# Second block: storing and reloading the transposed projections, and moving the layer weight split from GpSimd to VectorE

A Trainium2 kernel in raw Bass, reviewed for correctness before it was run.

## The reference

~~~python
import numpy as np
import jax
import jax.numpy as jnp
def _softmax(x, axis=-1):
    return jax.nn.softmax(x, axis=axis)
def _gelu(x):
    return jax.nn.gelu(x, approximate=True)
def _silu(x):
    return jax.nn.silu(x)
def _sigmoid(x):
    return jax.nn.sigmoid(x)
def _layernorm(x, axis=-1, eps=1e-05):
    m = jnp.mean(x, axis=axis, keepdims=True)
    v = jnp.var(x, axis=axis, keepdims=True)
    return (x - m) / jnp.sqrt(v + eps)
def _scatter_add(tgt, idx, src, axis=0):
    return tgt.at[idx].add(src)
def _segment_sum(src, seg, n):
    return jax.ops.segment_sum(src, seg, n)
kernel_name = 'mk_adj_preln_d2_adj_r2_3d5ef0'
def setup_inputs(seed: int=0):
    np.random.seed(seed)
    _w = jnp.asarray
    def _rec_inputs():
        import jax
        import jax.numpy as jnp
        _gk = jax.random.key(seed)
        x = -0.0005963 + 1.001 * jax.random.normal(jax.random.fold_in(_gk, 1), (3327, 256), jnp.float32)
        _a = jax.random.bernoulli(jax.random.fold_in(_gk, 2), 0.00240457, (3327, 3327))
        _af = _a.astype(jnp.float32)
        adj = _af
        return (x, adj)
    x, adj = _rec_inputs()
    def _L0_gnn_setup():
        import jax, jax.numpy as jnp
        import numpy as np
        N = 3072
        D_IN = 256
        D_OUT = 256
        DENSITY = 0.005
        key = jax.random.key(seed)
        ks = jax.random.split(key, 12)
        x = jax.random.normal(ks[0], (N, D_IN), dtype=jnp.float32)
        adj_a = (jax.random.uniform(ks[1], (N, N)) < DENSITY).astype(jnp.float32)
        adj_b = (jax.random.uniform(ks[2], (N, N)) < DENSITY).astype(jnp.float32)
        W_sa = jax.random.normal(ks[3], (D_IN, D_OUT), dtype=jnp.float32) * (1.414 / np.sqrt(D_IN + D_OUT))
        a_sa = jax.random.normal(ks[4], (1, 2 * D_OUT), dtype=jnp.float32) * (1.414 / np.sqrt(1 + 2 * D_OUT))
        stdv = 1.0 / np.sqrt(D_OUT)
        W_gcnb = jax.random.uniform(ks[5], (D_IN, D_OUT), minval=-stdv, maxval=stdv, dtype=jnp.float32)
        b_gcnb = jax.random.uniform(ks[6], (D_OUT,), minval=-stdv, maxval=stdv, dtype=jnp.float32)
        s = 1.0 / np.sqrt(2 * D_IN)
        Wa = jax.random.uniform(ks[7], (1, 2 * D_IN), minval=-s, maxval=s, dtype=jnp.float32)
        ba = jax.random.uniform(ks[8], (1,), minval=-s, maxval=s, dtype=jnp.float32)
        Wb = jax.random.uniform(ks[9], (1, 2 * D_IN), minval=-s, maxval=s, dtype=jnp.float32)
        bb = jax.random.uniform(ks[10], (1,), minval=-s, maxval=s, dtype=jnp.float32)
        return {'x': x, 'adj_a': adj_a, 'adj_b': adj_b, 'W_sa': W_sa, 'a_sa': a_sa, 'W_gcnb': W_gcnb, 'b_gcnb': b_gcnb, 'Wa': Wa, 'ba': ba, 'Wb': Wb, 'bb': bb}
    _L0_gnn_all = _L0_gnn_setup()
    _L0_gnn_in = {k: v for k, v in _L0_gnn_all.items() if k in ('W_sa', 'a_sa', 'W_gcnb', 'b_gcnb', 'Wa', 'ba', 'Wb', 'bb')}
    del _L0_gnn_all
    def _L1_gnn_setup():
        import jax, jax.numpy as jnp
        import numpy as np
        N = 4096
        D = 256
        L = 2
        NEG_SLOPE = 0.01
        def _gat_layer(x, W, adj):
            proj = x @ W
            Wh, Ws = jnp.split(proj, 2, axis=-1)
            scores = Wh @ Ws.T
            a = jax.nn.softmax(scores, axis=-1) * adj
            out = a @ Wh
            out = out + x
            return jax.nn.leaky_relu(out, NEG_SLOPE)
        key = jax.random.key(seed)
        k1, k2, k3 = jax.random.split(key, 3)
        inputs = jax.random.normal(k1, (N, D), dtype=jnp.float32)
        adj = jax.random.randint(k2, (N, N), 0, 2).astype(jnp.float32)
        W_stack = jax.random.normal(k3, (L, D, 2 * D), dtype=jnp.float32) * (1.0 / np.sqrt(D))
        return {'inputs': inputs, 'adj': adj, 'W_stack': W_stack}
    _L1_gnn_all = _L1_gnn_setup()
    _L1_gnn_in = {k: v for k, v in _L1_gnn_all.items() if k in ('W_stack',)}
    del _L1_gnn_all
    return {'x': x, 'adj': adj, 'L0_gnn_W_sa': _L0_gnn_in['W_sa'], 'L0_gnn_a_sa': _L0_gnn_in['a_sa'], 'L0_gnn_W_gcnb': _L0_gnn_in['W_gcnb'], 'L0_gnn_b_gcnb': _L0_gnn_in['b_gcnb'], 'L0_gnn_Wa': _L0_gnn_in['Wa'], 'L0_gnn_ba': _L0_gnn_in['ba'], 'L0_gnn_Wb': _L0_gnn_in['Wb'], 'L0_gnn_bb': _L0_gnn_in['bb'], 'L1_gnn_W_stack': _L1_gnn_in['W_stack']}
def reference(x, adj, L0_gnn_W_sa, L0_gnn_a_sa, L0_gnn_W_gcnb, L0_gnn_b_gcnb, L0_gnn_Wa, L0_gnn_ba, L0_gnn_Wb, L0_gnn_bb, L1_gnn_W_stack):
    import jax
    import jax.numpy as jnp
    def _L0_gnn_ref(x, adj_a, adj_b, W_sa, a_sa, W_gcnb, b_gcnb, Wa, ba, Wb, bb):
        import jax, jax.numpy as jnp
        import numpy as np
        N = 3072
        D_IN = 256
        D_OUT = 256
        DENSITY = 0.005
        type_sum_a = adj_a @ x
        type_sum_b = adj_b @ x
        attn_a = jax.nn.sigmoid(jnp.concatenate([type_sum_a, x], axis=1) @ Wa.T + ba)
        attn_b = jax.nn.sigmoid(jnp.concatenate([type_sum_b, x], axis=1) @ Wb.T + bb)
        h = x @ W_sa
        Hd = h.shape[1]
        s_left = h @ a_sa[0, :Hd]
        s_right = h @ a_sa[0, Hd:]
        scores = s_left[:, None] + s_right[None, :]
        e = jnp.where(adj_a != 0, jnp.exp(-jax.nn.leaky_relu(scores, 0.01)), 0.0)
        attn = e / (jnp.sum(e, axis=1, keepdims=True) + 1e-05)
        x_a = attn @ h
        x_b = adj_b @ (x @ W_gcnb) + b_gcnb
        return jax.nn.sigmoid(attn_a * x_a + attn_b * x_b)
    def _L1_gnn_ref(inputs, adj, W_stack):
        import jax, jax.numpy as jnp
        import numpy as np
        N = 4096
        D = 256
        L = 2
        NEG_SLOPE = 0.01
        def _gat_layer(x, W, adj):
            proj = x @ W
            Wh, Ws = jnp.split(proj, 2, axis=-1)
            scores = Wh @ Ws.T
            a = jax.nn.softmax(scores, axis=-1) * adj
            out = a @ Wh
            out = out + x
            return jax.nn.leaky_relu(out, NEG_SLOPE)
        x = inputs
        for l in range(W_stack.shape[0]):
            x = _gat_layer(x, W_stack[l], adj)
        return x
    h = jnp.maximum(_layernorm(x, axis=-1), 0.0)
    x = x + _L0_gnn_ref(h, adj, adj, L0_gnn_W_sa, L0_gnn_a_sa, L0_gnn_W_gcnb, L0_gnn_b_gcnb, L0_gnn_Wa, L0_gnn_ba, L0_gnn_Wb, L0_gnn_bb)
    h = jnp.maximum(_layernorm(x, axis=-1), 0.0)
    x = x + _L1_gnn_ref(h, adj, L1_gnn_W_stack)
    return x
_drawn_inputs = setup_inputs
def setup_inputs(seed=0):
    import zlib
    import numpy as np
    out = dict(_drawn_inputs(seed))
    spreads = {}
    factors = {'L0_gnn_a_sa': 8.0, 'L0_gnn_b_gcnb': 8.0, 'L0_gnn_Wa': 4.345, 'L1_gnn_W_stack': 3.669}
    for name, (base, spread) in spreads.items():
        noise = np.random.default_rng([zlib.crc32(name.encode()), seed]).standard_normal(out[name].shape)
        drawn = base * np.exp(spread * noise) if base else spread * noise
        out[name] = jnp.asarray(drawn.astype(out[name].dtype))
    for name, factor in factors.items():
        out[name] = (out[name] * factor).astype(out[name].dtype)
    return out
~~~

## The kernel before

This version passed the check below.

Parts that the change does not touch are left out, as marked.

~~~python
from contextlib import ExitStack
import concourse.bass as bass
from concourse import mybir
F32 = mybir.dt.float32
F32R = mybir.dt.float32r
U8 = mybir.dt.uint8
ALU = mybir.AluOpType
ACT = mybir.ActivationFunctionType
AX = mybir.AxisListType.X
P = 128
N = 3327
T = (N + P - 1) // P
NP = T * P
D = 256
K = D // P
PAIRS = T // 2
LAYERS = 2
SLOPE = 0.01
EPS_LN = 1e-5
EPS_DEN = 1e-5
GX = D + 2
HX = D + 4
WC = GX + HX + 2
X_PARTS = [(0, 8), (8, 16), (16, 22), (22, T)]
UNITS = T // 2
PART_J = [(0, 16), (16, T)]
C = 512
CHUNKS = (N + C - 1) // C
WIDTH = [C] * (CHUNKS - 1) + [NP - C * (CHUNKS - 1)]
REAL = [C] * (CHUNKS - 1) + [N - C * (CHUNKS - 1)]
BODY = 2 * CHUNKS
WHT_STORES = ((PAIRS + 1) // 2, PAIRS // 2)
BACK = [(0, 7), (7, PAIRS), (PAIRS, PAIRS + 7), (PAIRS + 7, T)]
LEAD = 14
def ring(slots, last=()):
    def build(steps):
        whole = (steps - len(last)) if last else steps
        return [i % slots for i in range(whole)] + list(last)
    return build
def before(slots, i):
    n = len(slots)
    j = i - 1
    while slots[j % n] != slots[i]:
        j -= 1
    return j
STAGE = ring(6, [3])(UNITS)
WORK1 = ring(5)(UNITS)
HALF1 = ring(3, [1])(UNITS)
SBANK = ring(5)(BODY)
TBANK = ring(2)(BODY)
WORK2 = ring(5)(BODY)
HALF2 = ring(3)(BODY)
ORDER = "S0 W5 T0 S1 W6 T1 S2 S3 T2 W0 S4 T3 W1 S5 T4 W2 S6 T5 W3 T6 W4".split()
ORDER0 = "S0 S1 S2 S3 T0 T1 T2 W0 S4 T3 W1 S5 T4 W2 S6 T5 W3 T6 W4".split()
EVACUATE = {0: (1,), 1: (2, 3), 2: (4,), 3: (5,), 4: (6,)}
def two_graph_blocks(nc, xt, adjt, wx, rows, wst, out):
    ctx = ExitStack()
    with ctx:
        def sb(name, shape, dt):
            return ctx.enter_context(nc.sbuf_tensor(name, shape, dt))
        def sem(name):
            return ctx.enter_context(nc.semaphore(name))
        adj8_d = nc.dram_tensor("adj8_scratch", [PAIRS, P, T, 2 * P], U8).ap()
        whT_d = nc.dram_tensor("whT_scratch", [T, P, 2 * K * P], F32).ap()
        x1_d = nc.dram_tensor("x1_scratch", [T, P, D], F32).ap()
        X = sb("X", [P, T, D], F32)
        RA = sb("RA", [P, T, 516], F32R)
        RB = sb("RB", [P, T * 516], F32R)
        G = RB[:, :].rearrange("p (t c) -> p t c", t=T)
        WsT = RB[:, 0:2 * K * NP].rearrange("p (s k n) -> p s k n", s=2, k=K)
        ROW = sb("ROW", [P, 2, NP], F32)
        SLB = ROW[:, 0, :]
        STG = ROW[:, 1, 0:6 * C].rearrange("p (s c) -> p s c", s=6)
        WRAW0 = ROW[:, 1, 0:2 * WC].rearrange("p (k c) -> p k c", k=K)
        AROW = ROW[:, 1, 2 * WC:2 * WC + 2 * D]
        WRAW1 = ROW[:, 0, 0:K * 2 * D].rearrange("p (k c) -> p k c", k=K)
        AF = sb("AF", [P, 5, C], F32)
        HN = AF[:, 4, :].rearrange("p (h c) -> p h c", h=2)
        FR = sb("FR", [P, 9, C], F32R)
        AH, AL, RR = 0, 3, 6
        HT = [FR[:, 2 * b:2 * b + 2, :].rearrange("p s (k n) -> p s k n", k=K) for b in range(2)]
        WHS = [FR[:, 4 + 2 * b:6 + 2 * b, :].rearrange("p h (s d n) -> p h s d n", s=2, d=K) for b in range(2)]
        WSL = FR[:, 8, :].rearrange("p (s k c) -> p s k c", s=2, k=K)
        A8 = sb("A8", [P, T, 2 * P], U8)
        WX = sb("WX", [P, 2, K, WC], F32R)
        PEB = sb("PEB", [P, 2, GX], F32)
        PAB = sb("PAB", [P, 2, GX], F32)
        BIAS = sb("BIAS", [P, GX], F32)
        IDN = sb("IDN", [P, P], F32)
        MV = sb("MV", [P, T, 2], F32)
        BN = sb("BN", [P, 2, 6], F32)
        LNT = sb("LNT", [P, 6, T], F32)
        RSTD, NMR = LNT[:, 4, :], LNT[:, 5, :]
        XA = sb("XA", [P, T, 2], F32)
        SR = sb("SR", [P, T], F32)
        COL = sb("COL", [P, 48], F32)
        WV = COL[:, 0:4].rearrange("p (s k) -> p s k", s=2)
        ZZ = COL[:, 4:8].rearrange("p (h c) -> p h c", h=2)
        SG = COL[:, 8:12].rearrange("p (h c) -> p h c", h=2)
        DN = COL[:, 12:14]
        CA = COL[:, 14:16]
        MX = COL[:, 16:16 + CHUNKS]
        SM = COL[:, 24:40].rearrange("p (h c) -> p h c", h=2)
        NMX = COL[:, 40:42]
        DEN = COL[:, 42:43]
        RIN = COL[:, 43:44]
        AG = COL[:, 44:48].rearrange("p (h c) -> p h c", h=2)
        PS = ctx.enter_context(nc.psum_tensor("PS", [P, 8, C], F32))
# ... lines 109 to 111 left out
        ident0 = sem("ident0")
        ident = sem("ident")
        stat0 = sem("stat0")
        stat = sem("stat")
        stat2 = sem("stat2")
        stat3 = sem("stat3")
        wv_step = sem("wv_step")
        w_ready = sem("w_ready")
        ln_in = sem("ln_in")
        ln_sqrt = sem("ln_sqrt")
# ... lines 122 to 158 left out
        x1_stored = sem("x1_stored")
        x_ready = sem("x_ready")
        w1_in = sem("w1_in")
        w1_hi = sem("w1_hi")
        w1_ready = sem("w1_ready")
        hn1_done = sem("hn1_done")
        tp1_done = sem("tp1_done")
        hthi1_done = sem("hthi1_done")
        htlo1_done = sem("htlo1_done")
        ws_mm = sem("ws_mm")
        wt_mm = sem("wt_mm")
        wh_mm = sem("wh_mm")
        wshi_done = sem("wshi_done")
        wslo_done = sem("wslo_done")
        wthi_done = sem("wthi_done")
        wtlo_done = sem("wtlo_done")
        whhi_done = sem("whhi_done")
        whlo_done = sem("whlo_done")
        whT_stored = [sem(f"whT_stored{b}") for b in range(2)]
        whT_full = [sem(f"whT_full{i}") for i in range(2)]
        adj8_full = [sem(f"adj8_full{i}") for i in range(2)]
        pad_zero = sem("pad_zero")
        sc_done = sem("sc_done")
        ev_done = sem("ev_done")
        max_done = sem("max_done")
        p_done = sem("p_done")
        t_done = sem("t_done")
        m_done = sem("m_done")
        ahi_done = sem("ahi_done")
        alo_done = sem("alo_done")
        av_done = sem("av_done")
        sum_step = sem("sum_step")
        rin_done = sem("rin_done")
        right_done = sem("right_done")
        o_read = sem("o_read")
        res_done = sem("res_done")
        x1_back = [sem(f"x1_back{i}") for i in range(len(BACK))]
# ... lines 196 to 203 left out
        def _(sp):
            for b in range(2):
                sp.sem_inc(whT_stored[b], 16)
            sp.dma_start(BIAS[:, :], rows[:, 2 * D:2 * D + GX]).then_inc(const_in, 16)
            sp.dma_start(AROW, rows[:, 0:2 * D]).then_inc(w_in, 16)
            sp.dma_start(WRAW0[:, :, 0:GX + D + 2], wx).then_inc(w_in, 16)
            for i, (t0, t1) in enumerate(X_PARTS):
                sp.dma_start(X[:, t0:t1, :], xt[:, t0:t1, :]).then_inc(x_in[i], 16)
            sp.wait_ge(w_ready, 2)
            def load_unit(pr, u, first):
                b, n = before(STAGE, u), STAGE[:u].count(STAGE[u])
                if not (first and n == 0):
                    read = sp.to_reg(pr * UNITS + (LEAD + b + 1))
                    stored = sp.to_reg(pr * (16 * stage_uses[STAGE[u]]) + 16 * n)
                    sp.wait_ge(w_ready, 2)
                    sp.wait_ge(adjr_done, read)
                    sp.wait_ge(masked, read)
                    sp.wait_ge(bytes_out[STAGE[u]], stored)
                sp.dma_start(STG[:, STAGE[u], :],
                             adjt[bass.ds(pr, 1), :, 2 * u:2 * u + 2, :].rearrange("o p j i -> p (o j i)"))\
                    .then_inc(stage_full[STAGE[u]], 16)
            for u in range(UNITS):
                load_unit(0, u, True)
            with sp.Fori(1, PAIRS) as pr:
                for u in range(UNITS):
                    load_unit(pr, u, False)
            sp.wait_ge(s_done, PAIRS * UNITS)
            for i in range(6):
                sp.wait_ge(bytes_out[i], 16 * PAIRS * stage_uses[i])
            def store_whT(layer, pr, b):
                reached = sp.to_reg(layer * PAIRS + pr + (1 + LEAD))
                sp.wait_ge(w_ready, 2)
                sp.wait_ge(wtlo_done, reached)
                sp.dma_start(whT_d[bass.ds(2 * pr, 2), :, :].rearrange("t p f -> p t f"),
                             FR[:, 4 + 2 * b:6 + 2 * b, :].bitcast(F32)).then_inc(whT_stored[b], 16)
            with sp.Fori(0, LAYERS) as layer:
                reached = sp.to_reg(layer * (PAIRS * BODY) + (LEAD - CHUNKS))
                sp.wait_ge(w_ready, 2)
                sp.wait_ge(t_done, reached)
                sp.dma_start(WRAW1, wst[bass.ds(layer, 1), :, :, :].rearrange("o p k c -> p (o k) c"))\
                  .then_inc(w1_in, 16)
                with sp.Fori(0, (PAIRS - 1) // 2) as half:
                    for j in range(2):
                        store_whT(layer, half * 2 + j, j)
                store_whT(layer, PAIRS - 1, 0)
                for b in range(2):
                    reached = sp.to_reg(layer * (16 * WHT_STORES[b]) + (16 * WHT_STORES[b] + 16))
                    sp.wait_ge(w_ready, 2)
                    sp.wait_ge(whT_stored[b], reached)
                with sp.Fori(0, PAIRS) as pr:
                    for h in range(2):
                        reached = sp.to_reg(layer * (PAIRS * BODY) + pr * BODY + (LEAD + CHUNKS * (h - 1)))
                        sp.wait_ge(w_ready, 2)
                        sp.wait_ge(sc_done, reached)
                        sp.dma_start(FR[:, RR + h, :].bitcast(F32),
                                     whT_d[bass.ds(2 * pr + h, 1), :, :].rearrange("o p f -> p (o f)"))\
                          .then_inc(whT_full[h], 16)
                    for g, (j0, j1) in enumerate(PART_J):
                        reached = sp.to_reg(layer * (PAIRS * BODY) + pr * BODY
                                            + (LEAD - CHUNKS + (j1 * P + C - 1) // C))
                        sp.wait_ge(w_ready, 2)
                        sp.wait_ge(m_done, reached)
                        sp.dma_start(A8[:, j0:j1, :],
                                     adj8_d[bass.ds(pr, 1), :, j0:j1, :].rearrange("o p j i -> p (o j) i"))\
                          .then_inc(adj8_full[g], 16)
            back = ROW[:, :, :].rearrange("p h (t d) -> p (h t) d", d=D)
            for i, (t0, t1) in enumerate(BACK):
                chunks = -(-t1 * D // C) if t1 <= PAIRS else CHUNKS + -(-(t1 - PAIRS) * D // C)
                sp.wait_ge(t_done, LEAD + LAYERS * PAIRS * BODY - BODY + chunks)
                sp.dma_start(back[:, t0:t1, :], x1_d[t0:t1, :, :].rearrange("t p d -> p t d"))\
                  .then_inc(x1_back[i], 16)
            full = T - 1
            for i, (t0, t1) in enumerate(BACK):
                t1 = min(t1, full)
                sp.wait_ge((early_out, late_out)[i // 2], i % 2 + 1)
                sp.dma_start(out[t0 * P:t1 * P, :].rearrange("(t p) d -> p t d", p=P), X[:, t0:t1, :])\
                  .then_inc(out_stored, 16)
            sp.dma_start(out[full * P:N, :], X[0:N - full * P, full, :]).then_inc(out_stored, 16)
            sp.wait_ge(out_stored, 16 * len(BACK) + 16)
            sp.wait_ge(x1_stored, 16 * PAIRS)
        @block.gpsimd
        def _(pool):
            pool.sem_inc(alo_done, LEAD)
            nc.gpsimd.memset(IDN[:, :], 0.0).then_inc(ident0, 1)
            nc.gpsimd.memset(RA[:, :, D:D + 1].bitcast(F32), 1.0).then_inc(ones_set, 1)
            nc.gpsimd.memset(RA[:, :, D + 1:D + 2].bitcast(F32), 0.0).then_inc(ones_set, 1)
            pool.wait_ge(ident0, 1)
            nc.gpsimd.affine_select(out=IDN[:, :], in_=IDN[:, :], compare_op=ALU.not_equal, fill=1.0,
                                    base=0, pattern=[[-1, P]], channel_multiplier=1).then_inc(ident, 1)
            with pool.Fori(0, PAIRS) as pr:
                for u in range(UNITS):
                    s = WORK1[u]
                    reached = pool.to_reg(pr * UNITS + (LEAD + before(WORK1, u) + 1))
                    left = pool.to_reg(pr + (1 + LEAD))
                    pool.wait_ge(ident, 1)
                    if u == 0:
                        pool.wait_ge(slb_done, left)
                    if u == 4:
                        pool.wait_ge(tp_done, PAIRS + LEAD)
                    pool.wait_ge(h2lo_done, 2 * u + (2 + LEAD))
                    pool.wait_ge(lo_done, reached)
                    nc.gpsimd.tensor_tensor(
                        AF[:, s, :].rearrange("p (j i) -> p j i", j=2),
                        SLB[:, bass.ds(pr * 256, 256)].unsqueeze(1).broadcast_to([P, 2, 256]),
                        SR[:, 2 * u:2 * u + 2].unsqueeze(2).broadcast_to([P, 2, 256]),
                        ALU.add).then_inc(s_done, 1)
                    landed = pool.to_reg(staged(pr, u))
                    pool.wait_ge(ident, 1)
                    pool.wait_ge(stage_full[STAGE[u]], landed)
                    pool.wait_ge(ident, 1)
                    pool.dma_start(adj8_d[bass.ds(pr, 1), :, 2 * u:2 * u + 2, :].rearrange("o p j i -> p (o j i)"),
                                   STG[:, STAGE[u], :]).then_inc(bytes_out[STAGE[u]], 16)
            pool.wait_ge(lo_done, PAIRS * UNITS + LEAD)
            with pool.Fori(0, LAYERS) as layer:
                landed = pool.to_reg(layer * 16 + 16)
                pool.wait_ge(ident, 1)
                pool.wait_ge(w1_in, landed)
                nc.gpsimd.tensor_copy(WX[:, 0, :, 0:2 * D], WRAW1).then_inc(w1_hi, 1)
                pool.wait_ge(w1_hi, layer + 1)
                nc.gpsimd.tensor_tensor(WX[:, 1, :, 0:2 * D], WRAW1, WX[:, 0, :, 0:2 * D].bitcast(F32),
                                        ALU.subtract).then_inc(w1_ready, 1)
                with pool.Fori(0, PAIRS) as pr:
                    pool.wait_ge(x_ready, layer * T + pr * 2 + 2)
                    pool.wait_ge(tp1_done, layer * PAIRS + pr + LEAD)
                    reached = pool.to_reg(layer * (PAIRS * BODY) + LEAD)
                    pool.wait_ge(ident, 1)
                    pool.wait_ge(av_done, reached)
                    nc.gpsimd.tensor_copy(HN, X[:, bass.ds(2 * pr, 2), :]).then_inc(hn1_done, 1)
                with pool.Fori(0, PAIRS) as pr:
                    for c in range(BODY):
                        w = WIDTH[c % CHUNKS]
                        pool.wait_ge(ahi_done, layer * (PAIRS * BODY) + pr * BODY + (c + 1))
                        nc.gpsimd.tensor_tensor(FR[:, AL + HALF2[c], 0:w], AF[:, WORK2[c], 0:w],
                                                FR[:, AH + HALF2[c], 0:w].bitcast(F32), ALU.subtract)\
                          .then_inc(alo_done, 1)
            back = ROW[:, :, :].rearrange("p h (t d) -> p (h t) d", d=D)
            for i, (t0, t1) in enumerate(BACK[:2]):
                pool.wait_ge(x_ready, LAYERS * T + t1)
                pool.wait_ge(x1_back[i], 16)
                nc.gpsimd.tensor_tensor(X[:, t0:t1, :], X[:, t0:t1, :], back[:, t0:t1, :], ALU.add)\
                  .then_inc(early_out, 1)
        @block.scalar
        def _(act):
# ... lines 347 to 378 left out
            normalise(1)
            with act.Fori(0, (PAIRS - 3) // 2) as half:
                p2 = half * 2
                for j in range(2):
                    transposed_high(p2 + (j + 1), (j + 1) % 2)
# ... lines 384 to 395 left out
            def high1(pr, u):
# ... lines 397 to 402 left out
                act.wait_ge(masked, pr * UNITS + (LEAD + u + 1))
                nc.scalar.activation(FR[:, AH + HALF1[i], :], AF[:, WORK1[i], :], ACT.Copy).then_inc(hi_done, 1)
            def post_copy(pr):
                for h in range(2):
# ... lines 407 to 468 left out
            units_act(0, False, True)
            with act.Fori(1, PAIRS - 1) as pr:
                units_act(pr, True, True)
            units_act(PAIRS - 1, True, False, True)
# ... lines 473 to 483 left out
                normalise2(pr)
            post_store(PAIRS - 1)
            roots(2, T - 2, T)
            act.wait_ge(ln_done, 3)
            act.wait_ge(x1_stored, 16 * PAIRS)
            normalise2(PAIRS - 1)
            def transposed_high2(base, pr, b):
                act.wait_ge(tp1_done, base + (pr + 1) + LEAD)
                if not isinstance(pr, int):
                    act.wait_ge(wh_mm, base + (pr - 1) + LEAD)
                nc.scalar.activation(HT[b][:, 0, :, :], PS[:, 7, :].rearrange("p (k n) -> p k n", k=K),
                                     ACT.Copy).then_inc(hthi1_done, 1)
            def outputs_high2(base, layer, pr, b):
                act.wait_ge(ws_mm, base + (pr + 1))
                nc.scalar.activation(WsT[:, 0, :, bass.ds(pr * 256, 256)],
                                     PS[:, 0, :].rearrange("p (k n) -> p k n", k=K), ACT.Copy)\
                  .then_inc(wshi_done, 1)
                act.wait_ge(wt_mm, base + (pr + 1))
                act.wait_ge(whT_stored[b], layer * (16 * WHT_STORES[b]) + (pr - b) * 8 + 16)
                nc.scalar.activation(WHS[b][:, :, 0, :, :],
                                     PS[:, 1, :].rearrange("p (d h n) -> p h d n", d=K, h=2), ACT.Copy)\
                  .then_inc(wthi_done, 1)
                act.wait_ge(wh_mm, base + (pr + 1) + LEAD)
                nc.scalar.activation(RA[:, bass.ds(2 * pr, 2), 0:D],
                                     PS[:, 2, :].rearrange("p (h c) -> p h c", h=2), ACT.Copy)\
                  .then_inc(whhi_done, 1)
            def exps(tile, h, parts):
                if parts[0] == 0:
                    act.wait_ge(max_done, tile + 1)
                for c in parts:
                    r = ROW[:, h, c * C:c * C + REAL[c]]
                    nc.scalar.activation(r, r, ACT.Exp, bias=NMX[:, h:h + 1], accum_out=SM[:, h, c:c + 1])\
                      .then_inc(p_done, 1)
            def high2(chunks, c):
                w, s = WIDTH[c % CHUNKS], HALF2[c]
                act.wait_ge(m_done, chunks + (LEAD + c + 1))
                act.wait_ge(av_done, chunks + (LEAD + before(HALF2, c) + 1))
                nc.scalar.activation(FR[:, AH + s, 0:w], AF[:, WORK2[c], 0:w], ACT.Copy).then_inc(ahi_done, 1)
            def right_part(chunks, tile, h):
                act.wait_ge(av_done, chunks + (LEAD + CHUNKS * (h + 1)))
# ... lines 524 to 526 left out
            def steps_act(chunks, tile, first, last):
                for h in range(2):
                    for k in range(CHUNKS):
# ... lines 530 to 532 left out
                        if k >= CHUNKS - 3 and not (last and h == 1):
                            exps(tile + (h + 1), 1 - h, ((0, 1), (2, 3), (4, 5, 6))[k - (CHUNKS - 3)])
            with act.Fori(0, LAYERS) as layer:
                base = layer * PAIRS
                act.wait_ge(av_done, layer * (PAIRS * BODY) + LEAD)
                transposed_high2(base, 0, 0)
                with act.Fori(0, (PAIRS - 1) // 2) as half:
                    p2 = half * 2
                    for j in range(2):
                        transposed_high2(base, p2 + (j + 1), (j + 1) % 2)
                        outputs_high2(base, layer, p2 + j, j)
                outputs_high2(base, layer, PAIRS - 1, 0)
                chunks0, tile0 = layer * (PAIRS * BODY), layer * T
                exps(tile0, 0, range(CHUNKS))
                steps_act(chunks0, tile0, True, False)
                with act.Fori(1, PAIRS - 1) as pr:
                    steps_act(chunks0 + pr * BODY, tile0 + pr * 2, False, False)
                steps_act(chunks0 + (PAIRS - 1) * BODY, tile0 + (T - 2), False, True)
                right_part(chunks0 + (PAIRS - 1) * BODY, tile0 + (T - 2), 1)
        @block.vector
        def _(dve):
            for s in (glo_done, h2lo_done, masked, lo_done, a_copied, wslo_done, wtlo_done, whlo_done,
                      ev_done, m_done, o_read):
                dve.sem_inc(s, LEAD)
            dve.wait_ge(w_in, 32)
# ... lines 558 to 570 left out
            dve.wait_ge(wv_step, 7)
            nc.vector.tensor_copy(WX[:, 0, :, :], WRAW0).then_inc(wv_step, 1)
            nc.vector.tensor_tensor(WSL[:, 1, :, :], WV[:, 0, :].unsqueeze(2).broadcast_to([P, K, P]),
                                    WSL[:, 0, :, :].bitcast(F32), ALU.subtract).then_inc(w_ready, 1)
            dve.wait_ge(wv_step, 8)
            nc.vector.tensor_tensor(WX[:, 1, :, :], WRAW0, WX[:, 0, :, :].bitcast(F32), ALU.subtract)\
              .then_inc(w_ready, 1)
            def statistics(pr, count):
                for h in range(2):
                    last = nc.vector.bn_stats(BN[:, h, :], X[:, bass.ds(2 * pr + h, 1), :].squeeze(1))
                last.then_inc(stat, 1)
                reached = dve.to_reg(count + 1)
                dve.wait_ge(w_ready, 2)
                dve.wait_ge(stat, reached)
                for h in range(2):
                    last = nc.vector.bn_aggr(AG[:, h, :], BN[:, h, :])
# ... lines 587 to 589 left out
                reached = dve.to_reg(count + 1)
                dve.wait_ge(w_ready, 2)
                dve.wait_ge(stat3, reached)
            def aggregate(i):
                dve.wait_ge(stat0, min(2 * i + 2, 2 * len(X_PARTS) - 1) if i else 2)
# ... lines 595 to 629 left out
            def transposed_low(pr, b):
                dve.wait_ge(hthi_done, pr + 1)
                nc.vector.tensor_tensor(HT[b][:, 1, :, :], PS[:, 4, :].rearrange("p (k n) -> p k n", k=K),
                                        HT[b][:, 0, :, :].bitcast(F32), ALU.subtract).then_inc(htlo_done, 1)
            def outputs_low(pr):
                for h in range(2):
                    g = G[:, bass.ds(2 * pr + h, 1), :].squeeze(1)
                    dve.wait_ge(ghi_done, pr * 2 + (h + 1))
                    nc.vector.tensor_tensor(g[:, GX:2 * GX], PS[:, h, 0:GX], g[:, 0:GX].bitcast(F32),
                                            ALU.subtract).then_inc(glo_done, 1)
                for h in range(2):
                    ra = RA[:, bass.ds(2 * pr + h, 1), :].squeeze(1)
# ... lines 642 to 644 left out
                    nc.vector.tensor_tensor(ra[:, GX:GX + D], PS[:, 2 + h, 0:D], ra[:, 0:D].bitcast(F32),
                                            ALU.subtract).then_inc(h2lo_done, 1)
            transposed_low(0, 0)
            with dve.Fori(0, (PAIRS - 1) // 2) as half:
# ... lines 649 to 662 left out
            def low1(pr, u):
                dve.wait_ge(hi_done, pr * UNITS + (u + 1))
                nc.vector.tensor_tensor(FR[:, AL + HALF1[u], :], AF[:, WORK1[u], :],
                                        FR[:, AH + HALF1[u], :].bitcast(F32), ALU.subtract).then_inc(lo_done, 1)
            def post_bias(pr):
                for h in range(2):
# ... lines 669 to 691 left out
            def post_x1(pr):
# ... lines 693 to 695 left out
                reached = dve.to_reg(pr + 1)
                dve.wait_ge(w_ready, 2)
                dve.wait_ge(x1_ready, reached)
                statistics(pr, pr)
            def units_dve(pr, post, more, final=False):
# ... lines 701 to 730 left out
            def transposed_low2(base, pr, b):
                dve.wait_ge(hthi1_done, base + (pr + 1))
                nc.vector.tensor_tensor(HT[b][:, 1, :, :], PS[:, 7, :].rearrange("p (k n) -> p k n", k=K),
                                        HT[b][:, 0, :, :].bitcast(F32), ALU.subtract).then_inc(htlo1_done, 1)
            def outputs_low2(base, pr, b):
                dve.wait_ge(wshi_done, base + (pr + 1))
                nc.vector.tensor_tensor(WsT[:, 1, :, bass.ds(pr * 256, 256)],
                                        PS[:, 0, :].rearrange("p (k n) -> p k n", k=K),
                                        WsT[:, 0, :, bass.ds(pr * 256, 256)].bitcast(F32), ALU.subtract)\
                  .then_inc(wslo_done, 1)
                dve.wait_ge(wthi_done, base + (pr + 1))
                for h in range(2):
                    last = nc.vector.tensor_tensor(
                        WHS[b][:, h, 1, :, :], PS[:, 1, :].rearrange("p (d h n) -> p h d n", d=K, h=2)[:, h, :, :],
                        WHS[b][:, h, 0, :, :].bitcast(F32), ALU.subtract)
                last.then_inc(wtlo_done, 1)
                dve.wait_ge(whhi_done, base + (pr + 1))
                nc.vector.tensor_tensor(RA[:, bass.ds(2 * pr, 2), D:2 * D],
                                        PS[:, 2, :].rearrange("p (h c) -> p h c", h=2),
                                        RA[:, bass.ds(2 * pr, 2), 0:D].bitcast(F32), ALU.subtract)\
                  .then_inc(whlo_done, 1)
            def evacuate(chunks, tile, c):
                h, k = c // CHUNKS, c % CHUNKS
                if k == 0:
                    dve.wait_ge(t_done, chunks + (LEAD + (h - 1) * CHUNKS))
                dve.wait_ge(sc_done, chunks + (LEAD + c + 1))
                nc.vector.tensor_scalar(ROW[:, h % 2, k * C:k * C + REAL[k]], PS[:, SBANK[c % BODY], 0:REAL[k]],
                                        1.0, None, ALU.mult, ALU.max, accum_out=MX[:, k:k + 1])\
                  .then_inc(ev_done, 1)
            def maximum(chunks, tile, h):
                dve.wait_ge(ev_done, chunks + (LEAD + (h + 1) * CHUNKS))
                nc.vector.reduce_max(NMX[:, h % 2:h % 2 + 1], MX, AX, negate=True).then_inc(max_done, 1)
                reached = dve.to_reg(tile + (h + 1))
                dve.wait_ge(w_ready, 2)
                dve.wait_ge(max_done, reached)
            def mask2(chunks, tile, c):
                h, k = c // CHUNKS, c % CHUNKS
                w = WIDTH[k]
                dve.wait_ge(t_done, chunks + (LEAD + c + 1))
                if h == 0 and k * (C // P) in (PART_J[0][0], PART_J[1][0]):
                    dve.wait_ge(adj8_full[int(k > 0)], (tile + 2) * 8)
                dve.wait_ge(alo_done, chunks + (LEAD + before(WORK2, c) + 1))
                j0, j1 = k * (C // P), k * (C // P) + w // P
                nc.vector.tensor_tensor(AF[:, WORK2[c], 0:w].rearrange("p (j i) -> p j i", i=P),
                                        PS[:, 5 + TBANK[c], 0:w].rearrange("p (j i) -> p j i", i=P),
                                        A8[:, j0:j1, h * P:(h + 1) * P], ALU.mult).then_inc(m_done, 1)
            def row_sum(chunks, tile, h):
                dve.wait_ge(p_done, chunks + (h + 1) * CHUNKS)
# ... lines 779 to 795 left out
                    nxt = (h + 1) * CHUNKS
                    for k in range(CHUNKS):
                        if scores and k == 0:
                            evacuate(chunks, tile, nxt)
                        if post and k == 0:
                            row_sum(chunks, tile, h - 1)
                        mask2(chunks, tile, h * CHUNKS + k)
                        if scores and k in EVACUATE:
                            for n in EVACUATE[k]:
                                evacuate(chunks, tile, nxt + n)
                        if post and k == 0:
                            sums_out(tile, h - 1)
                        if post and k == 1:
                            residual(tile, h - 1, X[:, bass.ds(2 * pr + (h - 1), 1), :].squeeze(1))
                        if scores and k == CHUNKS - 3:
                            maximum(chunks, tile, h + 1)
            with dve.Fori(0, LAYERS) as layer:
                base = layer * PAIRS
                transposed_low2(base, 0, 0)
                with dve.Fori(0, (PAIRS - 1) // 2) as half:
                    p2 = half * 2
                    for j in range(2):
                        transposed_low2(base, p2 + (j + 1), (j + 1) % 2)
                        outputs_low2(base, p2 + j, j)
                outputs_low2(base, PAIRS - 1, 0)
                chunks0, tile0 = layer * (PAIRS * BODY), layer * T
                for k in range(CHUNKS):
                    evacuate(chunks0, tile0, k)
                maximum(chunks0, tile0, 0)
                steps_dve(chunks0, tile0, 0, True, False)
                with dve.Fori(1, PAIRS - 1) as pr:
                    steps_dve(chunks0 + pr * BODY, tile0 + pr * 2, pr, False, False)
                steps_dve(chunks0 + (PAIRS - 1) * BODY, tile0 + (T - 2), PAIRS - 1, False, True)
                row_sum(chunks0 + (PAIRS - 1) * BODY, tile0 + (T - 2), 1)
                sums_out(tile0 + (T - 2), 1)
                residual(tile0 + (T - 2), 1, X[:, T - 1, :])
            back = ROW[:, :, :].rearrange("p h (t d) -> p (h t) d", d=D)
            for i, (t0, t1) in enumerate(BACK[2:]):
                dve.wait_ge(x_ready, LAYERS * T + t1)
                dve.wait_ge(x1_back[2 + i], 16)
# ... lines 836 to 838 left out
        def _(pe):
            for s in (tp_done, h2_mm, mm_done, tp1_done, wh_mm, sc_done, t_done, av_done):
                pe.sem_inc(s, LEAD)
            def product3(out, stationary, moving, n0=None):
                passes = [(0, 0), (0, 1), (1, 0)]
                for k in range(K):
                    for i, (a, b) in enumerate(passes):
                        last = nc.tensor.matmul(out, stationary(a, k), moving(b, k),
                                                start=(k == 0 and i == 0), stop=(k == K - 1 and i == 2))
# ... lines 848 to 857 left out
            def products0(pr, b):
# ... lines 859 to 861 left out
                for h in range(2):
                    pe.wait_ge(glo_done, pr * 2 + LEAD)
                    product3(PS[:, h, 0:GX], lambda a, k: HT[b][:, a, k, h * P:(h + 1) * P],
                             lambda c, k: WX[:, c, k, 0:GX]).then_inc(g_mm, 1)
                for h in range(2):
                    pe.wait_ge(h2lo_done, pr * 2 + LEAD)
                    product3(PS[:, 2 + h, 0:HX], lambda a, k: HT[b][:, a, k, h * P:(h + 1) * P],
                             lambda c, k: WX[:, c, k, GX:GX + HX]).then_inc(h2_mm, 1)
            pe.wait_ge(ident, 1)
            pe.wait_ge(w_ready, 2)
            transpose0(0)
            with pe.Fori(0, (PAIRS - 1) // 2) as half:
                p2 = half * 2
                for j in range(2):
                    pe.wait_ge(htlo_done, p2 + (j + 1))
# ... lines 877 to 882 left out
            pe.wait_ge(ones_set, 2)
            with pe.Fori(0, PAIRS) as pr:
                for u in range(UNITS):
                    s = HALF1[u]
# ... lines 887 to 929 left out
            def scores(chunks, tile, c):
                h, k = c // CHUNKS % 2, c % CHUNKS
                if k == 0:
                    pe.wait_ge(whT_full[h], (tile + (c // CHUNKS - h) + 2) * 8)
                pe.wait_ge(ev_done, chunks + (LEAD + c - c % BODY + before(SBANK, c % BODY) + 1))
                wht = FR[:, RR + h, :].rearrange("p (s d n) -> p s d n", s=2, d=K)
                product3(PS[:, SBANK[c % BODY], 0:WIDTH[k]], lambda a, d: wht[:, a, d, :],
                         lambda b, d: WsT[:, b, d, k * C:k * C + WIDTH[k]]).then_inc(sc_done, 1)
            def transposes(chunks, c):
                h, k = c // CHUNKS, c % CHUNKS
                pe.wait_ge(p_done, chunks + (c + 1))
                pe.wait_ge(m_done, chunks + (LEAD + before(TBANK, c) + 1))
                for b in range(WIDTH[k] // P):
                    last = nc.tensor.transpose(PS[:, 5 + TBANK[c], b * P:(b + 1) * P],
# ... lines 944 to 970 left out
            with pe.Fori(0, LAYERS) as layer:
                base = layer * PAIRS
                pe.wait_ge(w1_ready, layer + 1)
                pe.wait_ge(o_read, layer * T + LEAD)
                transpose2(base, 0)
# ... lines 976 to 995 left out
def kernel(x, adj, L0_gnn_W_sa, L0_gnn_a_sa, L0_gnn_W_gcnb, L0_gnn_b_gcnb, L0_gnn_Wa, L0_gnn_ba,
# ... lines 997 to 1017 left out
    args = [nc.dram_tensor(n, a.shape, mybir.dt.from_np(a.dtype), kind="ExternalInput").ap()
            for n, a in arrays.items()]
    out = nc.dram_tensor("out", (N, D), F32, kind="ExternalOutput").ap()
# ... lines 1021 to 1024 left out
~~~

## The change

The change shortens the seam between the projection phase and the attention phase of each second-block layer. The last projection pair's store gets its own semaphore, `whT_last`. SP can then load attention pair 0 as soon as the first twelve stores have landed, and it waits for the thirteenth only before pair 1. The high/low split of the layer weights moves from GpSimd to VectorE, so GpSimd can begin copying normalised rows into `HN` without waiting for the weight load.

~~~diff
--- before.py
+++ after.py
@@ -28,9 +28,8 @@
 CHUNKS = (N + C - 1) // C
 WIDTH = [C] * (CHUNKS - 1) + [NP - C * (CHUNKS - 1)]
 REAL = [C] * (CHUNKS - 1) + [N - C * (CHUNKS - 1)]
 BODY = 2 * CHUNKS
-WHT_STORES = ((PAIRS + 1) // 2, PAIRS // 2)
 BACK = [(0, 7), (7, PAIRS), (PAIRS, PAIRS + 7), (PAIRS + 7, T)]
 LEAD = 14
 def ring(slots, last=()):
     def build(steps):
@@ -173,8 +172,9 @@
         wthi_done = sem("wthi_done")
         wtlo_done = sem("wtlo_done")
         whhi_done = sem("whhi_done")
         whlo_done = sem("whlo_done")
+        whT_last = sem("whT_last")
         whT_stored = [sem(f"whT_stored{b}") for b in range(2)]
         whT_full = [sem(f"whT_full{i}") for i in range(2)]
         adj8_full = [sem(f"adj8_full{i}") for i in range(2)]
         pad_zero = sem("pad_zero")
@@ -229,44 +229,50 @@
                     load_unit(pr, u, False)
             sp.wait_ge(s_done, PAIRS * UNITS)
             for i in range(6):
                 sp.wait_ge(bytes_out[i], 16 * PAIRS * stage_uses[i])
-            def store_whT(layer, pr, b):
+            def load_pair(layer, pr):
+                for h in range(2):
+                    reached = sp.to_reg(layer * (PAIRS * BODY) + pr * BODY + (LEAD + CHUNKS * (h - 1)))
+                    sp.wait_ge(w_ready, 2)
+                    sp.wait_ge(sc_done, reached)
+                    sp.dma_start(FR[:, RR + h, :].bitcast(F32),
+                                 whT_d[bass.ds(2 * pr + h, 1), :, :].rearrange("o p f -> p (o f)"))\
+                      .then_inc(whT_full[h], 16)
+                for g, (j0, j1) in enumerate(PART_J):
+                    reached = sp.to_reg(layer * (PAIRS * BODY) + pr * BODY
+                                        + (LEAD - CHUNKS + (j1 * P + C - 1) // C))
+                    sp.wait_ge(w_ready, 2)
+                    sp.wait_ge(m_done, reached)
+                    sp.dma_start(A8[:, j0:j1, :],
+                                 adj8_d[bass.ds(pr, 1), :, j0:j1, :].rearrange("o p j i -> p (o j) i"))\
+                      .then_inc(adj8_full[g], 16)
+            def store_whT(layer, pr, b, stored):
                 reached = sp.to_reg(layer * PAIRS + pr + (1 + LEAD))
                 sp.wait_ge(w_ready, 2)
                 sp.wait_ge(wtlo_done, reached)
                 sp.dma_start(whT_d[bass.ds(2 * pr, 2), :, :].rearrange("t p f -> p t f"),
-                             FR[:, 4 + 2 * b:6 + 2 * b, :].bitcast(F32)).then_inc(whT_stored[b], 16)
+                             FR[:, 4 + 2 * b:6 + 2 * b, :].bitcast(F32)).then_inc(stored, 16)
             with sp.Fori(0, LAYERS) as layer:
                 reached = sp.to_reg(layer * (PAIRS * BODY) + (LEAD - CHUNKS))
                 sp.wait_ge(w_ready, 2)
                 sp.wait_ge(t_done, reached)
                 sp.dma_start(WRAW1, wst[bass.ds(layer, 1), :, :, :].rearrange("o p k c -> p (o k) c"))\
                   .then_inc(w1_in, 16)
                 with sp.Fori(0, (PAIRS - 1) // 2) as half:
                     for j in range(2):
-                        store_whT(layer, half * 2 + j, j)
-                store_whT(layer, PAIRS - 1, 0)
+                        store_whT(layer, half * 2 + j, j, whT_stored[j])
+                store_whT(layer, PAIRS - 1, 0, whT_last)
                 for b in range(2):
-                    reached = sp.to_reg(layer * (16 * WHT_STORES[b]) + (16 * WHT_STORES[b] + 16))
+                    reached = sp.to_reg(layer * (8 * (PAIRS - 1)) + (8 * (PAIRS - 1) + 16))
                     sp.wait_ge(w_ready, 2)
                     sp.wait_ge(whT_stored[b], reached)
-                with sp.Fori(0, PAIRS) as pr:
-                    for h in range(2):
-                        reached = sp.to_reg(layer * (PAIRS * BODY) + pr * BODY + (LEAD + CHUNKS * (h - 1)))
-                        sp.wait_ge(w_ready, 2)
-                        sp.wait_ge(sc_done, reached)
-                        sp.dma_start(FR[:, RR + h, :].bitcast(F32),
-                                     whT_d[bass.ds(2 * pr + h, 1), :, :].rearrange("o p f -> p (o f)"))\
-                          .then_inc(whT_full[h], 16)
-                    for g, (j0, j1) in enumerate(PART_J):
-                        reached = sp.to_reg(layer * (PAIRS * BODY) + pr * BODY
-                                            + (LEAD - CHUNKS + (j1 * P + C - 1) // C))
-                        sp.wait_ge(w_ready, 2)
-                        sp.wait_ge(m_done, reached)
-                        sp.dma_start(A8[:, j0:j1, :],
-                                     adj8_d[bass.ds(pr, 1), :, j0:j1, :].rearrange("o p j i -> p (o j) i"))\
-                          .then_inc(adj8_full[g], 16)
+                load_pair(layer, 0)
+                reached = sp.to_reg(layer * 16 + 16)
+                sp.wait_ge(w_ready, 2)
+                sp.wait_ge(whT_last, reached)
+                with sp.Fori(1, PAIRS) as pr:
+                    load_pair(layer, pr)
             back = ROW[:, :, :].rearrange("p h (t d) -> p (h t) d", d=D)
             for i, (t0, t1) in enumerate(BACK):
                 chunks = -(-t1 * D // C) if t1 <= PAIRS else CHUNKS + -(-(t1 - PAIRS) * D // C)
                 sp.wait_ge(t_done, LEAD + LAYERS * PAIRS * BODY - BODY + chunks)
@@ -314,15 +320,8 @@
                     pool.dma_start(adj8_d[bass.ds(pr, 1), :, 2 * u:2 * u + 2, :].rearrange("o p j i -> p (o j i)"),
                                    STG[:, STAGE[u], :]).then_inc(bytes_out[STAGE[u]], 16)
             pool.wait_ge(lo_done, PAIRS * UNITS + LEAD)
             with pool.Fori(0, LAYERS) as layer:
-                landed = pool.to_reg(layer * 16 + 16)
-                pool.wait_ge(ident, 1)
-                pool.wait_ge(w1_in, landed)
-                nc.gpsimd.tensor_copy(WX[:, 0, :, 0:2 * D], WRAW1).then_inc(w1_hi, 1)
-                pool.wait_ge(w1_hi, layer + 1)
-                nc.gpsimd.tensor_tensor(WX[:, 1, :, 0:2 * D], WRAW1, WX[:, 0, :, 0:2 * D].bitcast(F32),
-                                        ALU.subtract).then_inc(w1_ready, 1)
                 with pool.Fori(0, PAIRS) as pr:
                     pool.wait_ge(x_ready, layer * T + pr * 2 + 2)
                     pool.wait_ge(tp1_done, layer * PAIRS + pr + LEAD)
                     reached = pool.to_reg(layer * (PAIRS * BODY) + LEAD)
@@ -498,9 +497,9 @@
                 nc.scalar.activation(WsT[:, 0, :, bass.ds(pr * 256, 256)],
                                      PS[:, 0, :].rearrange("p (k n) -> p k n", k=K), ACT.Copy)\
                   .then_inc(wshi_done, 1)
                 act.wait_ge(wt_mm, base + (pr + 1))
-                act.wait_ge(whT_stored[b], layer * (16 * WHT_STORES[b]) + (pr - b) * 8 + 16)
+                act.wait_ge(whT_stored[b], layer * (8 * (PAIRS - 1)) + (pr - b) * 8 + 16)
                 nc.scalar.activation(WHS[b][:, :, 0, :, :],
                                      PS[:, 1, :].rearrange("p (d h n) -> p h d n", d=K, h=2), ACT.Copy)\
                   .then_inc(wthi_done, 1)
                 act.wait_ge(wh_mm, base + (pr + 1) + LEAD)
@@ -810,8 +809,13 @@
                         if scores and k == CHUNKS - 3:
                             maximum(chunks, tile, h + 1)
             with dve.Fori(0, LAYERS) as layer:
                 base = layer * PAIRS
+                dve.wait_ge(w1_in, layer * 16 + 16)
+                nc.vector.tensor_copy(WX[:, 0, :, 0:2 * D], WRAW1).then_inc(w1_hi, 1)
+                dve.wait_ge(w1_hi, layer + 1)
+                nc.vector.tensor_tensor(WX[:, 1, :, 0:2 * D], WRAW1, WX[:, 0, :, 0:2 * D].bitcast(F32),
+                                        ALU.subtract).then_inc(w1_ready, 1)
                 transposed_low2(base, 0, 0)
                 with dve.Fori(0, (PAIRS - 1) // 2) as half:
                     p2 = half * 2
                     for j in range(2):
~~~

## The check

The check is the build for the chip, then a run in the instruction-level simulator with its race detector on. The run must end, and the outputs must be finite and agree with the reference within bounds. The ways it can end:

A. it passes
B. a data race: two accesses to the same memory (SBUF, PSUM or DRAM) that nothing orders, a PSUM bank conflict among them
C. a semaphore race: a wait that different increments can meet, or an increment or clear that is not ordered with a wait and can change what the wait sees
D. deadlock or hang: instructions wait on each other for ever, whether the build finds the cycle, the simulator stops, or the run times out
E. NaN or inf turns up in an output or on the way
F. wrong values: finite, but they differ from the reference by more than the check allows
G. a read of memory that was never written or still holds another tile's data, or an access out of bounds
H. the build refuses the kernel: no space, an operand or instruction that the hardware rules do not allow, or a check of the builder such as low-precision accumulation
I. the chip stops the program with an error

## The review, before the run

Constants: T = 26, PAIRS = 13, CHUNKS = 7, BODY = 14, LEAD = 14, LAYERS = 2.

**Counts on the store semaphores.** Each `whT_stored[b]` starts at 16 and now gets six stores per layer. SP waits for `layer * 96 + 112`, which is 112 and then 208; both are exact. ACT waits for `layer * 96 + (pr - b) * 8 + 16`. For pr = 12, b = 0 that is 112 in layer 0, so all six earlier slot-0 stores have landed. `whT_last` is waited at 16 and 32, one store per layer. No count is wrong and no wait can be met by a different store.

**DRAM.** `load_pair(layer, 0)` reads `whT_d[0]` and `whT_d[1]`, written by store 0, which the `whT_stored[0]` wait covers. Rows 24 and 25 are read only by pair 12, after `whT_last`. Safe.

**SBUF slots of `FR` (the doubtful place).** `WHS[b]` is `FR[:, 4 + 2 * b:6 + 2 * b, :]`, so slot 0 is `FR[4:6]` and slot 1 is `FR[6:8]`.
- The attention loads write `FR[RR + h]`, which is 6 and 7. Those overlay `WHS[1]`, and the `whT_stored[1]` wait still covers them.
- The last store has b = 0 and reads `FR[4:6]`. In the attention phase GpSimd writes `FR[:, AL + HALF2[c], 0:w]` with `AL = 3` and `HALF2 = 0, 1, 2, 0, …`. Pair 0 therefore writes `FR[4]` at c = 1 and `FR[5]` at c = 2.

The old code had SP wait for all seven slot-0 stores before pair 0's loads. Every attention access inherited that order through `whT_full`.

Now only SP waits on `whT_last`, and it does so after `load_pair(layer, 0)`. GpSimd's write at c = 1 depends on `ahi_done`, then `m_done`, `t_done`, `p_done`, `sc_done`, and finally `whT_full[0]` and `adj8_full[0]` from pair 0's loads. All four pair-0 loads are issued before the `whT_last` wait, and their thresholds in layer 0 (7, 14, 11, 14) are met by the initial LEAD.

The scores interleaved with h = 0 belong to h = 1 and need only `whT_full[1]` at 16, also from pair 0. Nothing from pair 1 enters the chain. The store's read of `FR[4:6]` and GpSimd's write of `FR[4]` therefore have no path through the store's own semaphore between them.

Being issued earlier on the same SP queue does not supply one. The Trainium skill's "DMA: Bandwidth & Descriptors" says completion is not FIFO per issuing engine, and that the completion semaphore is the ordering an author has. It does say that within one ring an earlier descriptor has finished reading when a later one completes. Together with the long score chain, that makes corrupted values unlikely, but a detector that follows semaphores will still report the pair. The kernel's separate `x_in[i]` and `stage_full[i]` for DMAs on one queue suggest the checker grants no queue order.

**`WHS[0]` in the next layer.** ACT no longer waits for the last store directly. SP's `whT_last` wait precedes pair 1's loads, which all of layer 1 follows. Safe.

**Weight split on VectorE.** The read of `WRAW1` follows `w1_in`. The subtraction follows `w1_hi`. PE follows `w1_ready`. Later evacuations into `ROW[:, 0]` wait on `sc_done`, which follows `w1_ready` through PE. Layer 1's reload waits for `t_done` at 189, when the last h = 0 tile has been transposed. Earlier PE reads of `WX` precede the point VectorE has reached. Shapes are [128, 2, 512] on both sides, and VectorE already makes the same split from `WRAW0`.

**GpSimd starting earlier.** The `HN` copy overlays `AF[4]`. Layer 0 is covered by the total `lo_done` wait, and layer 1 by `av_done` at 196 and `tp1_done` at 27. Safe.

**Deadlock.** In layer 1 VectorE waits for `w1_in`, which needs only `t_done` at 189 and SP's completed pair-12 loads. No cycle.

**Least trust:** GpSimd's low-half writes in attention pair 0 against the last store from `WHS[0]`.

Chances: A 11%, B 81%, C 3%, D 2%, E 0.5%, F 1%, G 0.5%, H 0.5%, I 0.5%.

Forecast: B

## The result

The version passed the check.

## Why

**Last store's read of `FR[4:6]` against GpSimd's writes.** This is the riskiest place. Store 12 reads `FR[:, 4 + 2 * b:6 + 2 * b, :]` with b = 0. In pair 0 GpSimd writes `FR[:, AL + HALF2[c], 0:w]`, which is `FR[4]` at c = 1 and `FR[5]` at c = 2. No engine except SP waits on `whT_last`, and SP does so after `load_pair(layer, 0)`. The store increments nothing else, so no wait on its own semaphore carries its completion to GpSimd in pair 0.

What remains is SP's queue. GpSimd's write follows `ahi_done`, `m_done`, `t_done`, `p_done` and `sc_done`, back to PE's wait on `whT_full[0]` for a load issued after the store. The Trainium skill ("DMA: Bandwidth & Descriptors") says that within one queue of one SDMA engine, once a later descriptor completes, an earlier one has finished reading, though perhaps not writing.

Store and load both have 128 partitions as their slowest dimension, so by that page both use all 16 engines. The full 16 on `whT_full[0]` then means that every engine is past the store's reads. GpSimd overwrites the store's source, so a finished read is all it needs.

Had all of pair 0's loads been confined to fewer engines than the store, or issued from another queue, this order would have been lost (not run).

**The store's write to DRAM.** A semaphore covers this half. Rows 24 and 25 are read by pair 12 only. `sp.wait_ge(whT_last, reached)` with `layer * 16 + 16` stands before pair 1. Without it, pair 12's load would have had no wait on the store's own semaphore behind it (not run).

**Pair 0's loads.** They fill `FR[6]` and `FR[7]`, which are `WHS[1]`. The wait on `whT_stored[1]`, at 112 in layer 0 (initial 16 plus six stores), covers store 11's read. The same value on `whT_stored[0]` covers rows 0 and 1.

**Counts.** The threshold `layer * (8 * (PAIRS - 1))` adds 96 per layer, matching six stores per slot. At pr = 12 in layer 0 ACT waits for 112, which is all six earlier slot-0 stores. With the old `WHT_STORES` values, slot 0 would have been expected to gain 112 per layer. It now gains 96, so SP's wait would never have been met (not run).

**`WHS[0]` in layer 1.** ACT's wait of 112 there no longer includes store 12. SP's `whT_last` wait precedes pair 1's loads, and ACT's layer-end `av_done` wait lies behind those.

**Weight split.** `w1_in` orders the read of `WRAW1`, `w1_hi` orders the subtraction, and `w1_ready` releases PE. VectorE's later writes to `ROW[:, 0]` wait on `sc_done`, which lies behind `w1_ready`. Layer 1's reload waits for `t_done` at 189, which is 14 + 12·14 + 7, the end of the last h = 0 tile.

**Not settled.** The pass does not show why the detector accepted the `FR[4:6]` pair. It may grant read order within a queue, or it may not have flagged the pair for another reason. No run isolates this.

## On a chip

For the last store, the skill's DMA page supports the order on a chip: an earlier descriptor in the same ring has finished reading when a later one completes, and by that page's rule both transfers use all 16 engines. Nothing shown tests this on a chip, nor whether the new order of work saves time there.

## The review in hindsight

The forecast was B, and the version passed. The review found the right pair of accesses and was correct that no wait on the store's own semaphore joins them. The result refutes "a detector that follows semaphores will still report the pair", which the review supported with this: "The kernel's separate `x_in[i]` and `stage_full[i]` for DMAs on one queue suggest the checker grants no queue order."

Those semaphores track loads into SBUF, where a consumer needs a finished write, which by the skill a later descriptor's completion does not show. They say nothing about a finished read. The pair in doubt needs only a finished read, because the store's source is being overwritten.

The review had stated the rule that bears on this just before: "within one ring an earlier descriptor has finished reading when a later one completes". It used the rule only to call corruption "unlikely". It had traced GpSimd's chain back to `whT_full[0]`, but it did not work out that store and load each span 128 partitions, hence all 16 engines. With those two facts together the finished read follows by the page's own rule. How the detector treats such an order was assumed without evidence. The counts, the DRAM rows and the weight split were checked soundly.

## What to carry to other kernels

When a DMA's completion wait is moved later, split its obligations in two: who overwrites its source, and who reads or overwrites its destination. By the skill, a later descriptor that completes on the same queue of the same engine shows the earlier one has finished reading, but a later data descriptor does not show that it has finished writing, so for the destination a later data descriptor's completion alone is not enough. Where the source is left to this order, check from the slowest dimensions that both transfers use the same engines, and remember that the ordering the skill gives an author is the completion semaphore. Recompute every threshold on a semaphore that has lost an increment.
